# A change to a kernel

A Trainium2 kernel in raw Bass. Each change is traced through the code before it is run; then its result is given, and at the end why.

## The inputs

From the reference program:

~~~python
kernel_name = 'mk_vit_tower_cls_d1_tok_img768_r4_b87bd7'
~~~

The reference program's inputs, by name, type and shape:

~~~text
x: float32 [16, 3, 96, 96]
cls_tok: float32 [1, 1, 192]
L0_tok_W: float32 [3840, 192]
L0_tok_b: float32 [192]
L0_tok_gamma: float32 [192]
L0_tok_beta: float32 [192]
L0_attn_w_qkv: float32 [192, 576]
L0_attn_b_qkv: float32 [576]
L0_attn_w_l: float32 [12, 12]
L0_attn_b_l: float32 [12]
L0_attn_w_w: float32 [12, 12]
L0_attn_b_w: float32 [12]
L0_attn_w_proj: float32 [192, 192]
L0_attn_b_proj: float32 [192]
L0_ffn_router_w: float32 [8, 192]
L0_ffn_w1: float32 [8, 512, 192]
L0_ffn_w2: float32 [8, 192, 512]
~~~

## The kernel

This version passes the check below. Parts that the changes do not touch are left out, as marked.

~~~python
from contextlib import ExitStack
import concourse.bass as bass
from concourse import mybir
F32 = mybir.dt.float32
U32 = mybir.dt.uint32
I32 = mybir.dt.int32
ALU = mybir.AluOpType
ACT = mybir.ActivationFunctionType
AX = mybir.AxisListType
P = 128
IMAGES = 16
SIDE = 96
PATCH = 16
GRID = SIDE // PATCH
TOK = GRID * GRID + 1
T = IMAGES * TOK
TILES = -(-T // P)
TP = TILES * P
TAIL = T - (TILES - 1) * P
C = 192
HC = C // 2
HEADS = 12
DH = C // HEADS
SCALE = DH ** -0.5
EXPERTS = 8
INNER = 512
IC = INNER // P
TOPK = 2
FIRST, LAST = 0, EXPERTS - 1
ROUTED = range(1, EXPERTS - 1)
SLOTS = (TOPK * T - len(ROUTED)) // P + len(ROUTED)
GL = 3
MISS = 8192.0
WIN = PATCH + 2
KIN = 3 * WIN * WIN
KC = -(-(KIN + 1) // P)
LOADS = 4
KL = KC // LOADS
SHIFTS = 5
PAIRS = IMAGES // 2
GM = HEADS * TOK
GQ = HEADS // 3
CHK = 3 * TOK
EPS = 1e-5
STEP = 0.1
QH = 310
TILE_AFTER = {((P * (i + 1) - 1) // TOK if i < TILES - 1 else IMAGES - 1) // 2: i for i in range(TILES)}
def build(nc, pixels, patch_w, gamma, base, keep, ident, w_in, mix_l, bias_l, mix_w, bias_w,
          w_out, router, consts, w1, w2, out):
    with ExitStack() as ctx:
        def sb(name, shape, dt=F32):
            return ctx.enter_context(nc.sbuf_tensor(name, shape, dt))
        def sem(name):
            return ctx.enter_context(nc.semaphore(name))
        ps = ctx.enter_context(nc.psum_tensor("ps", [P, 8, 512], F32))
# ... lines 56 to 58 left out
        xk = early[:, 0:x_sz].rearrange("p (k t) -> p k t", k=KC)
        ws = early[:, x_sz:x_sz + KC * SHIFTS * C].rearrange("p (g s n) -> p g s n", g=LOADS, s=SHIFTS)
        ks = early[:, :].rearrange("p (c b n) -> p c b n", c=2, b=IMAGES)
        taken = [0]
        def part(size):
            taken[0] += size
            assert taken[0] <= 2 * IMAGES * GM
            return early[:, taken[0] - size:taken[0]]
# ... lines 67 to 71 left out
        ht = part(2 * INNER).rearrange("p (b i t) -> p b i t", b=2, i=IC)
        yo = part(4 * C).rearrange("p (b n) -> p b n", b=4)
        xrows = nc.dram_tensor("xrows", (SLOTS * P, C), F32, kind="Internal").ap()
        yrows = nc.dram_tensor("yrows", (SLOTS * P, C), F32, kind="Internal").ap()
        gam = sb("gam", [P, C])
        bas = sb("bas", [P, TILES, C])
        kee = sb("kee", [P, TILES])
        idn = sb("idn", [P, P])
        wqkv = sb("wqkv", [HC + 1, 2, 3 * C])
        wl = sb("wl", [HC, 2, HEADS])
        wm = sb("wm", [CHK, GQ, C])
        bw = sb("bw", [HC, 2])
# ... lines 84 to 95 left out
        ones = sb("ones", [P, P])
        h = sb("h", [P, TILES, C])
        xn = sb("xn", [P, TILES, C])
        xnt = sb("xnt", [HC + 1, 2, TP])
        xn3 = sb("xn3", [HC + 1, 2, IMAGES, CHK])
        x2t = sb("x2t", [HC, 2, TP])
        qt = sb("qt", [HC + 1, 2, TP])
        kt = sb("kt", [HC, 2, TP])
# ... lines 104 to 111 left out
        xsum = sb("xsum", [HC + 1, 2, IMAGES])
        vb = sb("vb", [HC, 2, IMAGES])
        prob = sb("prob", [P, 2, GM])
        mx = sb("mx", [P, 2, HEADS])
        sm = sb("sm", [P, 2, HEADS])
        pt = sb("pt", [CHK, 2, GQ, P])
        vs = sb("vs", [CHK, 2, 2, C])
        vw = sb("vw", [CHK, 2, 2, GQ, C])
        lg = sb("lg", [P, TILES, EXPERTS])
        pr = sb("pr", [P, TILES, EXPERTS])
# ... lines 122 to 146 left out
        wk = sb("wk", [P, 2, TILES])
# ... lines 148 to 151 left out
        ld_tok = sem("ld_tok")
        ld_att = sem("ld_att")
# ... lines 154 to 156 left out
        ones_set = sem("ones_set")
        pads_set = sem("pads_set")
        wpart = sem("wpart")
        wsum = sem("wsum")
        tok_done = sem("tok_done")
        ln_ready = sem("ln_ready")
        var_ready = sem("var_ready")
# ... lines 164 to 167 left out
        xn_ready = sem("xn_ready")
        xnt_ps = sem("xnt_ps")
        xnt_ready = sem("xnt_ready")
        x3_ready = sem("x3_ready")
        qk_ps = sem("qk_ps")
        q_ready = sem("q_ready")
        k_ready = sem("k_ready")
        xs_ready = sem("xs_ready")
        vs_ps = sem("vs_ps")
        ks_dve = sem("ks_dve")
        ks_act = sem("ks_act")
        ks_pool = sem("ks_pool")
        s_done = sem("s_done")
        v_done = sem("v_done")
        v_out = sem("v_out")
        sub_done = sem("sub_done")
        exp_done = sem("exp_done")
        den_done = sem("den_done")
        p_done = sem("p_done")
        vw0 = sem("vw0")
        vw1 = sem("vw1")
        pt_ps = sem("pt_ps")
        pt_done = sem("pt_done")
        pv_done = sem("pv_done")
# ... lines 192 to 231 left out
        def _(sp):
            for g in range(LOADS):
                sp.dma_start(ws[:, g, :, :], patch_w[g].rearrange("p (s n) -> p s n", s=SHIFTS)).then_inc(ld_w[g], 16)
            sp.dma_start(wqkv[:, :, :], w_in).then_inc(ld_att, 16)
            sp.dma_start(wl[:, :, :], mix_l).then_inc(ld_att, 16)
            sp.dma_start(bw[:, :], bias_w).then_inc(ld_att, 16)
            sp.dma_start(wm[:, :, :], mix_w).then_inc(ld_att, 16)
            sp.dma_start(wo[:, :, :], w_out).then_inc(ld_rt, 16)
            sp.dma_start(rw[:, :, :], router).then_inc(ld_rt, 16)
            sp.dma_start(con[:, :], consts).then_inc(ld_rt, 16)
            sp.wait_ge(tok_done, TILES)
            sp.dma_start(ks[HC:HC + 1, 0, :, :].rearrange("p b n -> p (b n)"), bias_l).then_inc(ld_bl, 16)
            for e in EXPERT_ORDER:
                sp.dma_start(w1s[:, e, :, :], w1[:, e, :, :]).then_inc(ld_e[e], 16)
                sp.dma_start(w2s[:, e, :, :], w2[:, e, :, :]).then_inc(ld_e[e], 16)
            sp.wait_ge(zero_set, 1)
            sp.dma_start(xrows.rearrange("(s p) n -> p s n", p=P),
                         zero[:, :].unsqueeze(1).to_broadcast([P, SLOTS, C])).then_inc(cleared, 16)
            sp.wait_ge(scattered, 16 * TOPK * TILES)
            for k in range(SLOTS // GL):
                sp.dma_start(xg[:, GL * k:GL * k + GL, :],
                             xrows[GL * P * k:GL * P * (k + 1), :].rearrange("(s p) n -> p s n", p=P)).then_inc(ld_g[k], 16)
            for s in range(SLOTS):
                sp.wait_ge(y_ready, s + 1)
                sp.dma_start(yrows[P * s:P * s + P, :], yo[:, s % 4, :]).then_inc(y_out[s % 4], 16)
            for i in range(TILES):
                n = P if i < TILES - 1 else TAIL
                sp.wait_ge(acc_done, TILES + i + 1)
                sp.dma_start(out[P * i:P * i + n, :], h[0:n, i, :]).then_inc(stored, 16)
            sp.wait_ge(stored, 16 * TILES)
        @block.gpsimd
        def _(pool):
            nc.gpsimd.memset(ones[:, :], 1.0).then_inc(ones_set, 1)
            pool.wait_ge(ones_set, 1)
            nc.gpsimd.memset(zero[:, :], 0.0).then_inc(zero_set, 1)
            for g in range(LOADS):
                pool.wait_ge(ld_w[g], 16)
                nc.gpsimd.tensor_tensor(ws[:, g, 2, :], ws[:, g, 2, :], ws[:, g, 3, :], ALU.add).then_inc(wpart, 1)
                pool.wait_ge(wpart, 2 * g + 1)
                nc.gpsimd.tensor_tensor(ws[:, g, 2, :], ws[:, g, 2, :], ws[:, g, 4, :], ALU.add).then_inc(wpart, 1)
            pool.wait_ge(xnt_ready, TILES)
            pool.wait_ge(pads_set, 4)
            for n in range(2):
                for c in range(2):
                    kk, b0 = HC + 1 - c, 8 * n
                    nc.gpsimd.tensor_copy(
                        xn3[0:kk, c, b0:b0 + 8, :].rearrange("p b (r m) -> p b r m", r=3),
                        xnt[0:kk, c, b0 * TOK:(b0 + 8) * TOK].rearrange("p (b m) -> p b m", b=8).unsqueeze(2).to_broadcast([kk, 8, 3, TOK]),
                    ).then_inc(x3_ready, 1)
            pool.wait_ge(k_ready, 2)
            pool.wait_ge(ld_att, 64)
            for g in POOL_G:
                for c in range(2):
                    scale_keys(nc.gpsimd, ks, kt, wl, c, g).then_inc(ks_pool, 1)
            for j in range(PAIRS):
                b = j % 2
                pool.wait_ge(den_done, j + 1)
                nc.gpsimd.tensor_tensor(
                    prob[:, b, :].rearrange("p (g m) -> p g m", g=HEADS), prob[:, b, :].rearrange("p (g m) -> p g m", g=HEADS),
                    sm[:, b, :].unsqueeze(2).to_broadcast([P, HEADS, TOK]), ALU.mult).then_inc(p_done, 1)
                pool.wait_ge(v_out, j + 1)
                if j >= 2:
                    pool.wait_ge(pv_done, j - 1)
                nc.gpsimd.tensor_tensor(
                    vw[:, b, 1, :, :], vs[:, b, 1, :].unsqueeze(1).to_broadcast([CHK, GQ, C]),
                    wm[:, :, :], ALU.mult).then_inc(vw1, 1)
            pool.wait_ge(cleared, 16)
            pool.wait_ge(x2_ready, TILES)
            pool.wait_ge(idx_ready, 1)
            for i in range(TILES):
                for k in range(TOPK):
                    nc.gpsimd.indirect_dma_start(
                        out=xrows, out_offset=bass.IndirectOffsetOnAxis(ap=sidx[:, k, i:i + 1], axis=0),
                        in_=xn[:, i, :], in_offset=None, bounds_check=SLOTS * P - 1, oob_is_err=False).then_inc(scattered, 16)
            for b in range(4):
                pool.wait_ge(y_out[b], 16 * len(range(b, SLOTS, 4)))
            for i in range(TILES):
                for k in range(TOPK):
                    nc.gpsimd.indirect_dma_start(
                        out=yg[:, i, k, :], out_offset=None, in_=yrows,
                        in_offset=bass.IndirectOffsetOnAxis(ap=gidx[:, k, i:i + 1], axis=0)).then_inc(back[i], 16)
            for i in range(TILES):
                pool.wait_ge(back[i], 16 * TOPK)
        @block.scalar
        def _(act):
            nc.scalar.preload_act_table_set("natural_log_exp_and_others")
            for g in range(LOADS):
                act.dma_start(xs[:, g, :], pixels[g]).then_inc(ld_x[g], 16)
            act.dma_start(gam[:, :], gamma).then_inc(ld_tok, 16)
            act.dma_start(bas[:, :, :], base).then_inc(ld_tok, 16)
            act.dma_start(kee[:, :], keep).then_inc(ld_tok, 16)
            act.dma_start(idn[:, :], ident).then_inc(ld_tok, 16)
            rounds = [0]
            def rsqrt(grp):
                a, z = grp[0], grp[-1] + 1
                rounds[0] += 1
                act.wait_ge(var_ready, rounds[0])
                nc.scalar.activation(rq[:, a:z], va[:, a:z], ACT.Ln).then_inc(ln_log, 1)
                act.wait_ge(ln_log, rounds[0])
                nc.scalar.activation(rq[:, a:z], rq[:, a:z], ACT.Exp, scale=-0.5).then_inc(rsq_ready, 1)
            for grp in GROUPS:
                rsqrt(grp)
            for n, grp in enumerate(GROUPS):
                act.wait_ge(ln_ready, n + 1)
                for i in grp:
                    nc.scalar.activation(h[:, i, :], ps[:, i, 0:C], ACT.Identity, scale=rs[:, i:i + 1],
# ... lines 338 to 340 left out
            for i in range(TILES):
                act.wait_ge(xnt_ps, i + 1)
                nc.scalar.activation(xnt[0:HC, :, P * i:P * i + P], ps[0:HC, 5 + i % 3, 0:2 * P].rearrange("p (c t) -> p c t", c=2),
                                     ACT.Copy).then_inc(xnt_ready, 1)
            for c in range(2):
                act.wait_ge(qk_ps, c + 1)
                nc.scalar.activation(qt[0:HC, c, 0:2 * QH].rearrange("p (a t) -> p a t", a=2), ps[0:HC, 2 * c:2 * c + 2, 0:QH],
                                     ACT.Copy, scale=SCALE).then_inc(q_ready, 1)
            act.wait_ge(k_ready, 2)
            act.wait_ge(ld_att, 64)
            for g in ACT_G:
                for c in range(2):
                    nc.scalar.activation(
                        ks[0:HC, c, :, g * TOK:(g + 1) * TOK], kt[:, c, 0:T].rearrange("p (b m) -> p b m", b=IMAGES),
                        ACT.Copy, scale=wl[:, c, g:g + 1]).then_inc(ks_act, 1)
            def values(j):
                act.wait_ge(v_done, j + 1)
                if j >= 2:
                    act.wait_ge(vw0, j - 1)
                    act.wait_ge(vw1, j - 1)
                nc.scalar.activation(vs[:, j % 2, :, :], ps[0:CHK, 2 + j % 2, 0:2 * C].rearrange("p (a n) -> p a n", a=2),
                                     ACT.Copy).then_inc(v_out, 1)
            def tile_t(i):
                act.wait_ge(x2t_ps, i + 1)
                nc.scalar.activation(x2t[:, :, P * i:P * i + P], ps[0:HC, 7, 0:2 * P].rearrange("p (c t) -> p c t", c=2),
                                     ACT.Copy).then_inc(x2t_ready, 1)
            def expo(j):
                act.wait_ge(sub_done, j + 1)
                nc.scalar.activation(prob[:, j % 2, :], prob[:, j % 2, :], ACT.Exp).then_inc(exp_done, 1)
            values(0)
            expo(0)
            for j in range(PAIRS):
                if j - 1 in TILE_AFTER:
                    rsqrt([TILE_AFTER[j - 1]])
                if j + 1 < PAIRS:
                    expo(j + 1)
                act.wait_ge(pt_ps, j + 1)
                if j >= 2:
                    act.wait_ge(pv_done, j - 1)
                nc.scalar.activation(pt[:, j % 2, :, :], ps[0:CHK, 4 + j % 2, :].rearrange("p (c n) -> p c n", c=GQ),
                                     ACT.Copy).then_inc(pt_done, 1)
                if j + 1 < PAIRS:
                    values(j + 1)
                if j - 1 in TILE_AFTER:
                    tile_t(TILE_AFTER[j - 1])
            rsqrt([TILES - 1])
            def hidden(n, i):
                act.wait_ge(w1_done, IC * n + i + 1)
                nc.scalar.activation(gt[:, n, i, 0:512], ps[:, i, :], ACT.Silu).then_inc(g_done, 1)
            def hidden_tail(n):
                act.wait_ge(w1t_done, n + 1)
                nc.scalar.activation(gt[:, n, :, 512:T], ps[:, 4, 0:IC * (T - 512)].rearrange("p (i t) -> p i t", i=IC),
                                     ACT.Silu).then_inc(g_done, 1)
# ... lines 394 to 397 left out
            hidden_tail(0)
            act.wait_ge(lg_ready, 1)
            nc.scalar.activation(pr[:, :, :], lg[:, :, :], ACT.Exp).then_inc(ex_ready, 1)
            for s in range(SLOTS + 1):
                if s < SLOTS:
                    act.wait_ge(hid_ps, s + 1)
                    nc.scalar.activation(hs[:, s % 2, :], ps[:, s % 2, :], ACT.Silu).then_inc(hid_ready, 1)
                if s >= 1:
                    act.wait_ge(y_ps, s)
                    if s >= 5:
                        act.wait_ge(y_out[(s - 1) % 4], 16 * ((s - 1) // 4))
                    nc.scalar.activation(yo[:, (s - 1) % 4, :], ps[:, 4 + (s - 1) % 2, 0:C], ACT.Copy).then_inc(y_ready, 1)
            for i in range(IC):
                hidden(1, i)
            hidden_tail(1)
        @block.vector
        def _(dve):
            count = [0]
            rounds = [0]
            def link(ins):
                count[0] += 1
                ins.then_inc(dchain, 1)
                dve.wait_ge(dchain, count[0])
            def stats(src, grp):
                for i in grp:
                    last = nc.vector.bn_stats(st[:, i, :], src(i))
                link(last)
                for i in grp:
                    last = nc.vector.bn_aggr(mv[:, i, :], st[:, i, :])
                link(last)
            def shift_out(grp, signal):
                a, z = grp[0], grp[-1] + 1
                nc.vector.scalar_tensor_tensor(out=nm[:, a:z], in0=mv[:, a:z, 0], scalar=-1.0, in1=rs[:, a:z],
                                               op0=ALU.mult, op1=ALU.mult).then_inc(signal, 1)
            def spread(grp):
                a, z = grp[0], grp[-1] + 1
                nc.vector.tensor_scalar(va[:, a:z], mv[:, a:z, 1], EPS, None, ALU.add).then_inc(var_ready, 1)
            def rstd(grp):
                a, z = grp[0], grp[-1] + 1
                rounds[0] += 1
                dve.wait_ge(rsq_ready, rounds[0])
                link(nc.vector.tensor_tensor(nt[:, a:z], rq[:, a:z], rq[:, a:z], ALU.mult))
                link(nc.vector.scalar_tensor_tensor(out=nt[:, a:z], in0=nt[:, a:z], scalar=-0.5, in1=va[:, a:z],
                                                    op0=ALU.mult, op1=ALU.mult))
                link(nc.vector.scalar_tensor_tensor(out=rs[:, a:z], in0=nt[:, a:z], scalar=1.5, in1=rq[:, a:z],
                                                    op0=ALU.add, op1=ALU.mult))
            nc.vector.memset(xnt[HC:HC + 1, 0, :], 1.0).then_inc(pads_set, 1)
            nc.vector.memset(qt[HC:HC + 1, 0, :], 1.0).then_inc(pads_set, 1)
            nc.vector.memset(ot[HC:HC + 1, 0, :], 1.0).then_inc(pads_set, 1)
            nc.vector.memset(ot[0:HC, :, T:TP], 0.0).then_inc(pads_set, 1)
            for g in range(LOADS):
                dve.wait_ge(ld_w[g], 16)
                link(nc.vector.tensor_tensor(ws[:, g, 0, :], ws[:, g, 0, :], ws[:, g, 1, :], ALU.add))
                dve.wait_ge(wpart, 2 * g + 2)
                nc.vector.tensor_tensor(ws[:, g, 0, :], ws[:, g, 0, :], ws[:, g, 2, :], ALU.add).then_inc(wsum, 1)
            dve.wait_ge(ld_tok, 64)
            for grp in GROUPS:
                dve.wait_ge(tok_done, grp[-1] + 1)
                stats(lambda i: ps[:, i, 0:C], grp)
                spread(grp)
# ... lines 458 to 469 left out
            for grp in GROUPS:
                rstd(grp)
                for i in grp:
                    nc.vector.tensor_scalar(xn[:, i, :], h[:, i, :], mv[:, i, 0:1], rs[:, i:i + 1],
                                            ALU.subtract, ALU.mult).then_inc(xn_ready, 1)
            for c in range(2):
                dve.wait_ge(qk_ps, 3 + c)
                nc.vector.tensor_copy(kt[:, c, 0:2 * QH].rearrange("p (a t) -> p a t", a=2),
                                      ps[0:HC, 4 + 2 * c:6 + 2 * c, 0:QH]).then_inc(k_ready, 1)
            dve.wait_ge(k_ready, 2)
            dve.wait_ge(ld_att, 64)
            for g in DVE_G:
                for c in range(2):
                    scale_keys(nc.vector, ks, kt, wl, c, g).then_inc(ks_dve, 1)
            dve.wait_ge(pads_set, 4)
            nc.vector.reduce_sum(xsum[:, 0, :], xnt[:, 0, 0:T].rearrange("p (b m) -> p b m", b=IMAGES), AX.X).then_inc(xs_ready, 1)
            nc.vector.reduce_sum(xsum[0:HC, 1, :], xnt[0:HC, 1, 0:T].rearrange("p (b m) -> p b m", b=IMAGES), AX.X).then_inc(xs_ready, 1)
            dve.wait_ge(vs_ps, 1)
            for c in range(2):
                last = nc.vector.tensor_scalar(vb[:, c, :], ps[0:HC, 6, c * IMAGES:(c + 1) * IMAGES], bw[:, c:c + 1], None, ALU.mult)
            link(last)
            def soft_a(j):
                b = j % 2
                dve.wait_ge(s_done, j + 1)
                sc = ps[:, b, 0:GM].rearrange("p (g m) -> p g m", g=HEADS)
                link(nc.vector.reduce_max(mx[:, b, :], sc, AX.X))
                if j >= 2:
                    dve.wait_ge(pt_ps, j - 1)
                nc.vector.tensor_tensor(prob[:, b, :].rearrange("p (g m) -> p g m", g=HEADS), sc,
                                        mx[:, b, :].unsqueeze(2).to_broadcast([P, HEADS, TOK]), ALU.subtract).then_inc(sub_done, 1)
            def soft_b(j):
                b = j % 2
                dve.wait_ge(exp_done, j + 1)
                link(nc.vector.reduce_sum(sm[:, b, :], prob[:, b, :].rearrange("p (g m) -> p g m", g=HEADS), AX.X))
                nc.vector.reciprocal(sm[:, b, :], sm[:, b, :]).then_inc(den_done, 1)
            def values0(j):
                b = j % 2
                dve.wait_ge(v_out, j + 1)
                if j >= 2:
                    dve.wait_ge(pv_done, j - 1)
                nc.vector.tensor_tensor(vw[:, b, 0, :, :], vs[:, b, 0, :].unsqueeze(1).to_broadcast([CHK, GQ, C]),
                                        wm[:, :, :], ALU.mult).then_inc(vw0, 1)
            def heads_out(j):
                dve.wait_ge(pv_done, j + 1)
                nc.vector.tensor_tensor(
                    ot[0:HC, :, 2 * j * TOK:2 * (j + 1) * TOK].rearrange("p c (a t) -> p c a t", a=2),
                    ps[0:HC, 6, 0:4 * TOK].rearrange("p (c a t) -> p c a t", c=2, a=2),
                    vb[:, :, 2 * j:2 * j + 2].unsqueeze(3).to_broadcast([HC, 2, 2, TOK]), ALU.add).then_inc(ot_done, 1)
            def norm2a(i):
                dve.wait_ge(pj_done, i + 1)
                nc.vector.tensor_tensor(h[:, i, :], h[:, i, :], ps[:, 7, 0:C], ALU.add).then_inc(h1_ready, 1)
                dve.wait_ge(h1_ready, i + 1)
                stats(lambda k: h[:, k, :], [i])
                spread([i])
            def norm2b(i):
                rstd([i])
                nc.vector.tensor_scalar(xn[:, i, :], h[:, i, :], mv[:, i, 0:1], rs[:, i:i + 1],
                                        ALU.subtract, ALU.mult).then_inc(x2_ready, 1)
            def choose(i):
                dve.wait_ge(lg_ps, i + 1)
                nc.vector.tensor_copy(lg[:, i, :], ps[:, 7, 0:EXPERTS]).then_inc(lg_out, 1)
                dve.wait_ge(lg_out, i + 1)
                link(nc.vector.max(top[:, i, :], lg[:, i, :]))
                link(nc.vector.max_index(tid[:, i, :], top[:, i, :], lg[:, i, :]))
            soft_a(0)
            values0(0)
            soft_b(0)
            for j in range(PAIRS):
                if j + 1 < PAIRS:
                    soft_a(j + 1)
                if j - 1 in TILE_AFTER:
                    norm2b(TILE_AFTER[j - 1])
                if j + 1 < PAIRS:
                    soft_b(j + 1)
                    values0(j + 1)
                heads_out(j)
                if j - 1 in TILE_AFTER:
                    choose(TILE_AFTER[j - 1])
# ... lines 548 to 605 left out
            def share(n, i, signal):
                rows = P if i < TILES - 1 else TAIL
                k = n * TILES + i
                dve.wait_ge(w2_done, k + 1)
                e = (FIRST, LAST)[n]
                ins = nc.vector.scalar_tensor_tensor(out=h[0:rows, i, :], in0=ps[0:rows, 4 + k % 3, 0:C], scalar=cw[0:rows, i, e:e + 1],
                                                     in1=h[0:rows, i, :], op0=ALU.mult, op1=ALU.add)
                ins.then_inc(acc_done, 1)
                if signal:
                    dve.wait_ge(acc_done, k + 1)
            def routed_share(i):
                dve.wait_ge(back[i], 16 * TOPK)
                for k in range(TOPK):
                    link(nc.vector.scalar_tensor_tensor(out=h[:, i, :], in0=yg[:, i, k, :], scalar=wk[:, k, i:i + 1],
                                                        in1=h[:, i, :], op0=ALU.mult, op1=ALU.add))
# ... lines 621 to 639 left out
        def _(pe):
            for g in range(LOADS):
                pe.wait_ge(ld_x[g], 16)
                pe.wait_ge(wsum, g + 1)
                wk = ws[:, g, 0, :].rearrange("p (k n) -> p k n", k=KL)
                for k in range(KL):
                    for i in range(TILES):
                        m = nc.tensor.matmul(ps[:, i, 0:C], xk[:, g * KL + k, P * i:P * i + P], wk[:, k, :],
                                             start=(g == 0 and k == 0), stop=(g == LOADS - 1 and k == KL - 1))
                        if g == LOADS - 1 and k == KL - 1:
                            m.then_inc(tok_done, 1)
            for i in range(TILES):
                pe.wait_ge(xn_ready, i + 1)
                if i >= 3:
                    pe.wait_ge(xnt_ready, i - 2)
                for c in range(2):
                    m = nc.tensor.transpose(ps[0:HC, 5 + i % 3, P * c:P * c + P], xn[:, i, HC * c:HC * c + HC], idn[:, :])
                m.then_inc(xnt_ps, 1)
            pe.wait_ge(ld_att, 64)
            pe.wait_ge(pads_set, 4)
            pe.wait_ge(xnt_ready, TILES)
            for n in range(4):
                for a in range(2):
                    for c in range(2):
                        kk = HC + 1 - c
                        m = nc.tensor.matmul(ps[0:HC, 2 * n + a, 0:QH], wqkv[0:kk, c, HC * n:HC * n + HC],
                                             xnt[0:kk, c, QH * a:QH * a + QH], start=(c == 0), stop=(c == 1))
                m.then_inc(qk_ps, 1)
            def scores(j):
                if j >= 2:
                    pe.wait_ge(sub_done, j - 1)
                for c in range(2):
                    kk = HC + 1 - c
                    for a in range(2):
                        img = 2 * j + a
                        m = nc.tensor.matmul(ps[64 * a:64 * a + 64, j % 2, 0:GM], qt[0:kk, c, img * TOK:img * TOK + 64],
                                             ks[0:kk, c, img, :], start=(c == 0), stop=(c == 1))
                m.then_inc(s_done, 1)
            def values(j):
                pe.wait_ge(x3_ready, 2 if j < PAIRS // 2 else 4)
                if j >= 2:
                    pe.wait_ge(v_out, j - 1)
                for a in range(2):
                    img = 2 * j + a
                    for c in range(2):
                        kk = HC + 1 - c
                        m = nc.tensor.matmul(ps[0:CHK, 2 + j % 2, C * a:C * a + C], xn3[0:kk, c, img, :], wqkv[0:kk, c, 2 * C:3 * C],
                                             start=(c == 0), stop=(c == 1))
                m.then_inc(v_done, 1)
            def turn(j):
                pe.wait_ge(p_done, j + 1)
                if j >= 2:
                    pe.wait_ge(pt_done, j - 1)
                for c in range(GQ):
                    m = nc.tensor.transpose(ps[0:CHK, 4 + j % 2, P * c:P * c + P], prob[:, j % 2, CHK * c:CHK * c + CHK], idn[:, :])
                m.then_inc(pt_ps, 1)
            def weigh(j):
                b = j % 2
                pe.wait_ge(pt_done, j + 1)
                pe.wait_ge(vw0, j + 1)
                pe.wait_ge(vw1, j + 1)
                if j >= 1:
                    pe.wait_ge(ot_done, j)
                for c in range(2):
                    for a in range(2):
                        o = (2 * c + a) * TOK
                        for q in range(GQ):
                            m = nc.tensor.matmul(ps[0:HC, 6, o:o + TOK], vw[:, b, a, q, HC * c:HC * c + HC],
                                                 pt[:, b, q, 64 * a:64 * a + TOK], start=(q == 0), stop=(q == GQ - 1))
                m.then_inc(pv_done, 1)
            def project(i):
                pe.wait_ge(ot_done, {v: k for k, v in TILE_AFTER.items()}[i] + 1)
                if i >= 1:
                    pe.wait_ge(lg_out, i)
                for c in range(2):
                    kk = HC + 1 - c
                    m = nc.tensor.matmul(ps[:, 7, 0:C], ot[0:kk, c, P * i:P * i + P], wo[0:kk, c, :], start=(c == 0), stop=(c == 1))
                m.then_inc(pj_done, 1)
            def turn2(i):
                pe.wait_ge(x2_ready, i + 1)
                for c in range(2):
                    m = nc.tensor.transpose(ps[0:HC, 7, P * c:P * c + P], xn[:, i, HC * c:HC * c + HC], idn[:, :])
                m.then_inc(x2t_ps, 1)
            def logits(i):
                pe.wait_ge(x2t_ready, i + 1)
                for c in range(2):
                    m = nc.tensor.matmul(ps[:, 7, 0:EXPERTS], x2t[:, c, P * i:P * i + P], rw[:, c, :], start=(c == 0), stop=(c == 1))
                m.then_inc(lg_ps, 1)
            pe.wait_ge(q_ready, 2)
            values(0)
            pe.wait_ge(xs_ready, 2)
            pe.wait_ge(k_ready, 2)
            for n in range(2):
                for c in range(2):
                    kk = HC + 1 - c
                    m = nc.tensor.matmul(ps[0:HC, 6, n * IMAGES:(n + 1) * IMAGES], wqkv[0:kk, c, 2 * C + HC * n:2 * C + HC * n + HC],
                                         xsum[0:kk, c, :], start=(c == 0), stop=(c == 1))
            m.then_inc(vs_ps, 1)
            pe.wait_ge(ks_dve, 2 * len(DVE_G))
            pe.wait_ge(ks_act, 2 * len(ACT_G))
            pe.wait_ge(ks_pool, 2 * len(POOL_G))
            pe.wait_ge(ld_bl, 16)
            scores(0)
            pe.wait_ge(ld_rt, 48)
            for j in range(PAIRS):
                if j + 1 < PAIRS:
                    scores(j + 1)
                if j == 0:
                    pass
                turn(j)
                if j + 1 < PAIRS:
                    values(j + 1)
                if j - 1 in TILE_AFTER:
                    turn2(TILE_AFTER[j - 1])
                weigh(j)
# ... lines 755 to 758 left out
            def up(n, i):
                e = (FIRST, LAST)[n]
                for c in range(2):
                    m = nc.tensor.matmul(ps[:, i, :], w1s[:, e, c, P * i:P * i + P], x2t[:, c, 0:512], start=(c == 0), stop=(c == 1))
                m.then_inc(w1_done, 1)
            def up_tail(n):
                e = (FIRST, LAST)[n]
                for i in range(IC):
                    for c in range(2):
                        o = (T - 512) * i
                        m = nc.tensor.matmul(ps[:, 4, o:o + T - 512], w1s[:, e, c, P * i:P * i + P], x2t[:, c, 512:T],
                                             start=(c == 0), stop=(c == 1))
                m.then_inc(w1t_done, 1)
            def down(n, i):
                rows = P if i < TILES - 1 else TAIL
                k = n * TILES + i
                if k >= 3:
                    pe.wait_ge(acc_done, k - 2)
                for q in range(IC):
                    m = nc.tensor.matmul(ps[0:rows, 4 + k % 3, 0:C], gt[:, n, q, P * i:P * i + rows], w2s[:, (FIRST, LAST)[n], q, :],
                                         start=(q == 0), stop=(q == IC - 1))
                m.then_inc(w2_done, 1)
# ... lines 781 to 791 left out
            pe.wait_ge(lg_out, TILES)
            pe.wait_ge(ones_set, 1)
            picks = om[:, :, :].rearrange("p i e -> p (i e)")
            nc.tensor.matmul(ps[:, 7, 0:TILES * EXPERTS], earlier_token, picks, start=True, stop=True)
# ... lines 796 to 806 left out
            def turn_in(s):
                pe.wait_ge(ld_g[s // GL], 16)
                if s >= 1:
                    pe.wait_ge(xgt_ready, s)
                else:
                    pe.wait_ge(acc_done, TILES)
                for c in range(2):
                    m = nc.tensor.transpose(ps[0:HC, 6, P * c:P * c + P], xg[:, s, HC * c:HC * c + HC], idn[:, :])
                m.then_inc(xg_ps, 1)
# ... lines 816 to 827 left out
            def turn_hidden(s):
                pe.wait_ge(hid_ready, s + 1)
                if s >= 2:
                    pe.wait_ge(ht_ready, s - 1)
                for q in range(IC):
                    m = nc.tensor.transpose(ps[:, 2 + s % 2, P * q:P * q + P], hs[:, s % 2, P * q:P * q + P], idn[:, :])
                m.then_inc(ht_ps, 1)
            def narrow(s):
                pe.wait_ge(ht_ready, s + 1)
                if s >= 2:
                    pe.wait_ge(y_ready, s - 1)
                for q in range(IC):
                    m = nc.tensor.matmul(ps[:, 4 + s % 2, 0:C], ht[:, s % 2, q, :],
                                         w2s[:, bass.ds(expert[s], 1), q, :].rearrange("p a n -> p (a n)"),
                                         start=(q == 0), stop=(q == IC - 1))
                m.then_inc(y_ps, 1)
# ... lines 844 to 865 left out
EXPERT_ORDER = [FIRST, *ROUTED, LAST]
CONSTS = (P, P + TILES * EXPERTS, P + TILES * EXPERTS + TILES * TILES)
CONSTS += (CONSTS[-1] + EXPERTS * EXPERTS,)
CONSTS += (CONSTS[-1] + TILES,)
CONSTS += (CONSTS[-1] + SLOTS,)
CONSTS += (CONSTS[-1] + EXPERTS,)
GROUPS = ([0, 1, 2], [3, 4])
DVE_G = range(0, 6)
ACT_G = range(6, 9)
POOL_G = range(9, 12)
def scale_keys(eng, ks, kt, wl, c, g):
    return eng.tensor_scalar(ks[0:HC, c, :, g * TOK:(g + 1) * TOK], kt[:, c, 0:T].rearrange("p (b m) -> p b m", b=IMAGES),
                             wl[:, c, g:g + 1], None, ALU.mult)
def kernel(x, cls_tok, L0_tok_W, L0_tok_b, L0_tok_gamma, L0_tok_beta, L0_attn_w_qkv, L0_attn_b_qkv, L0_attn_w_l, L0_attn_b_l,
           L0_attn_w_w, L0_attn_b_w, L0_attn_w_proj, L0_attn_b_proj, L0_ffn_router_w, L0_ffn_w1, L0_ffn_w2):
    import numpy as np
# ... lines 882 to 907 left out
    keep = keep.reshape(TILES, P).T
    def halves(w, bias=None):
        w = w.reshape(2, HC, -1).transpose(1, 0, 2)
        if bias is None:
            return w
        row = np.zeros((1, 2, w.shape[2]), np.float32)
        row[0, 0] = bias
        return np.concatenate([w, row])
# ... lines 916 to 923 left out
    arrays = {
# ... lines 925 to 928 left out
        "bias_l": np.tile(np.repeat(f(L0_attn_b_l), TOK), IMAGES)[None],
# ... lines 930 to 939 left out
    for name, a in arrays.items():
        sent[f"in_{name}"] = np.ascontiguousarray(a)
        args.append(nc.dram_tensor(f"in_{name}", a.shape, F32, kind="ExternalInput").ap())
    args.append(nc.dram_tensor("out", (T, C), F32, kind="ExternalOutput").ap())
# ... lines 944 to 947 left out
~~~

## The check

Each version is built for the chip and then run in the instruction-level simulator with its race detector on. The run must end, and the outputs must be finite and agree with the reference within bounds. A version can fail by a data race, a semaphore race, a deadlock, NaN or inf, wrong values, a read of memory that it has not written, or a refusal by the build. The simulator fills memory that was never written with NaN and refuses most reads of bytes that still belong to an earlier tile. The race detector takes semaphore waits and drains, with what follows from them, as order. Queue order serves between TensorE's matmuls and transposes, except in the row-tile case below; on another engine it does not order a compute instruction's write after an earlier compute instruction's read, whatever the distance. It also counts as data races, when nothing orders them, two engines on one PSUM bank and 32-partition quadrant, reads included; two matmuls from different row tiles of one tiling mode into one bank and quadrant; and two Pool instructions in which different Q7 cores both read or both write the same 16 partitions, the cores being counted from each operand's start partition. A wait on an engine's compute instruction covers its earlier compute instructions. Most reads of SBUF or PSUM bytes last written under another tensor's name are refused, padding included.

## Change 1, to the kernel above

~~~diff
--- before.py
+++ after.py
@@ -72,6 +72,7 @@
         ht = part(2 * INNER).rearrange("p (b i t) -> p b i t", b=2, i=IC)
         yo = part(4 * C).rearrange("p (b n) -> p b n", b=4)
         xrows = nc.dram_tensor("xrows", (SLOTS * P, C), F32, kind="Internal").ap()
+        vrows = nc.dram_tensor("vrows", (T, C), F32, kind="Internal").ap()
         yrows = nc.dram_tensor("yrows", (SLOTS * P, C), F32, kind="Internal").ap()
         gam = sb("gam", [P, C])
         bas = sb("bas", [P, TILES, C])
@@ -97,7 +98,8 @@
         h = sb("h", [P, TILES, C])
         xn = sb("xn", [P, TILES, C])
         xnt = sb("xnt", [HC + 1, 2, TP])
-        xn3 = sb("xn3", [HC + 1, 2, IMAGES, CHK])
+        vn = sb("vn", [P, TILES, C])
+        v3 = sb("v3", [CHK, IMAGES, C])
         x2t = sb("x2t", [HC, 2, TP])
         qt = sb("qt", [HC + 1, 2, TP])
         kt = sb("kt", [HC, 2, TP])
@@ -115,7 +117,6 @@
         mx = sb("mx", [P, 2, HEADS])
         sm = sb("sm", [P, 2, HEADS])
         pt = sb("pt", [CHK, 2, GQ, P])
-        vs = sb("vs", [CHK, 2, 2, C])
         vw = sb("vw", [CHK, 2, 2, GQ, C])
         lg = sb("lg", [P, TILES, EXPERTS])
         pr = sb("pr", [P, TILES, EXPERTS])
@@ -168,7 +169,6 @@
         xn_ready = sem("xn_ready")
         xnt_ps = sem("xnt_ps")
         xnt_ready = sem("xnt_ready")
-        x3_ready = sem("x3_ready")
         qk_ps = sem("qk_ps")
         q_ready = sem("q_ready")
         k_ready = sem("k_ready")
@@ -176,16 +176,15 @@
         vs_ps = sem("vs_ps")
         ks_dve = sem("ks_dve")
         ks_act = sem("ks_act")
-        ks_pool = sem("ks_pool")
         s_done = sem("s_done")
-        v_done = sem("v_done")
-        v_out = sem("v_out")
+        vn_ps = sem("vn_ps")
+        vn_ready = sem("vn_ready")
+        v_sent = sem("v_sent")
+        v_back = sem("v_back")
         sub_done = sem("sub_done")
         exp_done = sem("exp_done")
-        den_done = sem("den_done")
         p_done = sem("p_done")
-        vw0 = sem("vw0")
-        vw1 = sem("vw1")
+        vw_done = sem("vw_done")
         pt_ps = sem("pt_ps")
         pt_done = sem("pt_done")
         pv_done = sem("pv_done")
@@ -241,6 +240,13 @@
             sp.dma_start(con[:, :], consts).then_inc(ld_rt, 16)
             sp.wait_ge(tok_done, TILES)
             sp.dma_start(ks[HC:HC + 1, 0, :, :].rearrange("p b n -> p (b n)"), bias_l).then_inc(ld_bl, 16)
+            for i in range(TILES):
+                n = P if i < TILES - 1 else TAIL
+                sp.wait_ge(vn_ready, i + 1)
+                sp.dma_start(vrows[P * i:P * i + n, :], vn[0:n, i, :]).then_inc(v_sent, 16)
+            sp.wait_ge(v_sent, 16 * TILES)
+            for r in range(3):
+                sp.dma_start(v3[TOK * r:TOK * r + TOK, :, :], vrows.rearrange("(b m) n -> m b n", m=TOK)).then_inc(v_back, 16)
             for e in EXPERT_ORDER:
                 sp.dma_start(w1s[:, e, :, :], w1[:, e, :, :]).then_inc(ld_e[e], 16)
                 sp.dma_start(w2s[:, e, :, :], w2[:, e, :, :]).then_inc(ld_e[e], 16)
@@ -269,32 +275,15 @@
                 nc.gpsimd.tensor_tensor(ws[:, g, 2, :], ws[:, g, 2, :], ws[:, g, 3, :], ALU.add).then_inc(wpart, 1)
                 pool.wait_ge(wpart, 2 * g + 1)
                 nc.gpsimd.tensor_tensor(ws[:, g, 2, :], ws[:, g, 2, :], ws[:, g, 4, :], ALU.add).then_inc(wpart, 1)
-            pool.wait_ge(xnt_ready, TILES)
-            pool.wait_ge(pads_set, 4)
-            for n in range(2):
-                for c in range(2):
-                    kk, b0 = HC + 1 - c, 8 * n
-                    nc.gpsimd.tensor_copy(
-                        xn3[0:kk, c, b0:b0 + 8, :].rearrange("p b (r m) -> p b r m", r=3),
-                        xnt[0:kk, c, b0 * TOK:(b0 + 8) * TOK].rearrange("p (b m) -> p b m", b=8).unsqueeze(2).to_broadcast([kk, 8, 3, TOK]),
-                    ).then_inc(x3_ready, 1)
-            pool.wait_ge(k_ready, 2)
+            pool.wait_ge(v_back, 48)
             pool.wait_ge(ld_att, 64)
-            for g in POOL_G:
-                for c in range(2):
-                    scale_keys(nc.gpsimd, ks, kt, wl, c, g).then_inc(ks_pool, 1)
             for j in range(PAIRS):
-                b = j % 2
-                pool.wait_ge(den_done, j + 1)
-                nc.gpsimd.tensor_tensor(
-                    prob[:, b, :].rearrange("p (g m) -> p g m", g=HEADS), prob[:, b, :].rearrange("p (g m) -> p g m", g=HEADS),
-                    sm[:, b, :].unsqueeze(2).to_broadcast([P, HEADS, TOK]), ALU.mult).then_inc(p_done, 1)
-                pool.wait_ge(v_out, j + 1)
                 if j >= 2:
                     pool.wait_ge(pv_done, j - 1)
-                nc.gpsimd.tensor_tensor(
-                    vw[:, b, 1, :, :], vs[:, b, 1, :].unsqueeze(1).to_broadcast([CHK, GQ, C]),
-                    wm[:, :, :], ALU.mult).then_inc(vw1, 1)
+                for a in range(2):
+                    nc.gpsimd.tensor_tensor(
+                        vw[:, j % 2, a, :, :], v3[:, 2 * j + a, :].unsqueeze(1).to_broadcast([CHK, GQ, C]),
+                        wm[:, :, :], ALU.mult).then_inc(vw_done, 1)
             pool.wait_ge(cleared, 16)
             pool.wait_ge(x2_ready, TILES)
             pool.wait_ge(idx_ready, 1)
@@ -342,24 +331,24 @@
                 act.wait_ge(xnt_ps, i + 1)
                 nc.scalar.activation(xnt[0:HC, :, P * i:P * i + P], ps[0:HC, 5 + i % 3, 0:2 * P].rearrange("p (c t) -> p c t", c=2),
                                      ACT.Copy).then_inc(xnt_ready, 1)
+            def act_scale(c, g):
+                nc.scalar.activation(
+                    ks[0:HC, c, :, g * TOK:(g + 1) * TOK], kt[:, c, 0:T].rearrange("p (b m) -> p b m", b=IMAGES),
+                    ACT.Copy, scale=wl[:, c, g:g + 1]).then_inc(ks_act, 1)
+            for i in range(TILES):
+                act.wait_ge(vn_ps, i + 1)
+                nc.scalar.activation(vn[:, i, :], ps[:, V_BANKS[i], 0:C], ACT.Copy).then_inc(vn_ready, 1)
+            act.wait_ge(k_ready, 1)
+            act.wait_ge(ld_att, 64)
+            for g in ACT_G:
+                act_scale(0, g)
             for c in range(2):
-                act.wait_ge(qk_ps, c + 1)
+                act.wait_ge(qk_ps, 3 + c)
                 nc.scalar.activation(qt[0:HC, c, 0:2 * QH].rearrange("p (a t) -> p a t", a=2), ps[0:HC, 2 * c:2 * c + 2, 0:QH],
                                      ACT.Copy, scale=SCALE).then_inc(q_ready, 1)
             act.wait_ge(k_ready, 2)
-            act.wait_ge(ld_att, 64)
             for g in ACT_G:
-                for c in range(2):
-                    nc.scalar.activation(
-                        ks[0:HC, c, :, g * TOK:(g + 1) * TOK], kt[:, c, 0:T].rearrange("p (b m) -> p b m", b=IMAGES),
-                        ACT.Copy, scale=wl[:, c, g:g + 1]).then_inc(ks_act, 1)
-            def values(j):
-                act.wait_ge(v_done, j + 1)
-                if j >= 2:
-                    act.wait_ge(vw0, j - 1)
-                    act.wait_ge(vw1, j - 1)
-                nc.scalar.activation(vs[:, j % 2, :, :], ps[0:CHK, 2 + j % 2, 0:2 * C].rearrange("p (a n) -> p a n", a=2),
-                                     ACT.Copy).then_inc(v_out, 1)
+                act_scale(1, g)
             def tile_t(i):
                 act.wait_ge(x2t_ps, i + 1)
                 nc.scalar.activation(x2t[:, :, P * i:P * i + P], ps[0:HC, 7, 0:2 * P].rearrange("p (c t) -> p c t", c=2),
@@ -367,7 +356,6 @@
             def expo(j):
                 act.wait_ge(sub_done, j + 1)
                 nc.scalar.activation(prob[:, j % 2, :], prob[:, j % 2, :], ACT.Exp).then_inc(exp_done, 1)
-            values(0)
             expo(0)
             for j in range(PAIRS):
                 if j - 1 in TILE_AFTER:
@@ -379,8 +367,6 @@
                     act.wait_ge(pv_done, j - 1)
                 nc.scalar.activation(pt[:, j % 2, :, :], ps[0:CHK, 4 + j % 2, :].rearrange("p (c n) -> p c n", c=GQ),
                                      ACT.Copy).then_inc(pt_done, 1)
-                if j + 1 < PAIRS:
-                    values(j + 1)
                 if j - 1 in TILE_AFTER:
                     tile_t(TILE_AFTER[j - 1])
             rsqrt([TILES - 1])
@@ -473,14 +459,15 @@
                     nc.vector.tensor_scalar(xn[:, i, :], h[:, i, :], mv[:, i, 0:1], rs[:, i:i + 1],
                                             ALU.subtract, ALU.mult).then_inc(xn_ready, 1)
             for c in range(2):
-                dve.wait_ge(qk_ps, 3 + c)
+                dve.wait_ge(qk_ps, 1 + c)
                 nc.vector.tensor_copy(kt[:, c, 0:2 * QH].rearrange("p (a t) -> p a t", a=2),
                                       ps[0:HC, 4 + 2 * c:6 + 2 * c, 0:QH]).then_inc(k_ready, 1)
-            dve.wait_ge(k_ready, 2)
-            dve.wait_ge(ld_att, 64)
-            for g in DVE_G:
-                for c in range(2):
-                    scale_keys(nc.vector, ks, kt, wl, c, g).then_inc(ks_dve, 1)
+                dve.wait_ge(k_ready, 1 + c)
+                if c == 0:
+                    dve.wait_ge(ld_att, 64)
+                for g in DVE_G:
+                    nc.vector.tensor_scalar(ks[0:HC, c, :, g * TOK:(g + 1) * TOK], kt[:, c, 0:T].rearrange("p (b m) -> p b m", b=IMAGES),
+                                            wl[:, c, g:g + 1], None, ALU.mult).then_inc(ks_dve, 1)
             dve.wait_ge(pads_set, 4)
             nc.vector.reduce_sum(xsum[:, 0, :], xnt[:, 0, 0:T].rearrange("p (b m) -> p b m", b=IMAGES), AX.X).then_inc(xs_ready, 1)
             nc.vector.reduce_sum(xsum[0:HC, 1, :], xnt[0:HC, 1, 0:T].rearrange("p (b m) -> p b m", b=IMAGES), AX.X).then_inc(xs_ready, 1)
@@ -500,15 +487,10 @@
             def soft_b(j):
                 b = j % 2
                 dve.wait_ge(exp_done, j + 1)
-                link(nc.vector.reduce_sum(sm[:, b, :], prob[:, b, :].rearrange("p (g m) -> p g m", g=HEADS), AX.X))
-                nc.vector.reciprocal(sm[:, b, :], sm[:, b, :]).then_inc(den_done, 1)
-            def values0(j):
-                b = j % 2
-                dve.wait_ge(v_out, j + 1)
-                if j >= 2:
-                    dve.wait_ge(pv_done, j - 1)
-                nc.vector.tensor_tensor(vw[:, b, 0, :, :], vs[:, b, 0, :].unsqueeze(1).to_broadcast([CHK, GQ, C]),
-                                        wm[:, :, :], ALU.mult).then_inc(vw0, 1)
+                pb = prob[:, b, :].rearrange("p (g m) -> p g m", g=HEADS)
+                link(nc.vector.reduce_sum(sm[:, b, :], pb, AX.X))
+                link(nc.vector.reciprocal(sm[:, b, :], sm[:, b, :]))
+                nc.vector.tensor_tensor(pb, pb, sm[:, b, :].unsqueeze(2).to_broadcast([P, HEADS, TOK]), ALU.mult).then_inc(p_done, 1)
             def heads_out(j):
                 dve.wait_ge(pv_done, j + 1)
                 nc.vector.tensor_tensor(
@@ -532,7 +514,6 @@
                 link(nc.vector.max(top[:, i, :], lg[:, i, :]))
                 link(nc.vector.max_index(tid[:, i, :], top[:, i, :], lg[:, i, :]))
             soft_a(0)
-            values0(0)
             soft_b(0)
             for j in range(PAIRS):
                 if j + 1 < PAIRS:
@@ -541,7 +522,6 @@
                     norm2b(TILE_AFTER[j - 1])
                 if j + 1 < PAIRS:
                     soft_b(j + 1)
-                    values0(j + 1)
                 heads_out(j)
                 if j - 1 in TILE_AFTER:
                     choose(TILE_AFTER[j - 1])
@@ -642,12 +622,12 @@
                 pe.wait_ge(ld_x[g], 16)
                 pe.wait_ge(wsum, g + 1)
                 wk = ws[:, g, 0, :].rearrange("p (k n) -> p k n", k=KL)
-                for k in range(KL):
-                    for i in range(TILES):
-                        m = nc.tensor.matmul(ps[:, i, 0:C], xk[:, g * KL + k, P * i:P * i + P], wk[:, k, :],
-                                             start=(g == 0 and k == 0), stop=(g == LOADS - 1 and k == KL - 1))
-                        if g == LOADS - 1 and k == KL - 1:
-                            m.then_inc(tok_done, 1)
+                order = [(k, i) for k in range(KL) for i in range(TILES)] if g < LOADS - 1 else [(k, i) for i in range(TILES) for k in range(KL)]
+                for k, i in order:
+                    m = nc.tensor.matmul(ps[:, i, 0:C], xk[:, g * KL + k, P * i:P * i + P], wk[:, k, :],
+                                         start=(g == 0 and k == 0), stop=(g == LOADS - 1 and k == KL - 1))
+                    if g == LOADS - 1 and k == KL - 1:
+                        m.then_inc(tok_done, 1)
             for i in range(TILES):
                 pe.wait_ge(xn_ready, i + 1)
                 if i >= 3:
@@ -658,7 +638,17 @@
             pe.wait_ge(ld_att, 64)
             pe.wait_ge(pads_set, 4)
             pe.wait_ge(xnt_ready, TILES)
-            for n in range(4):
+            for i in range(TILES):
+                for c in range(2):
+                    kk = HC + 1 - c
+                    m = nc.tensor.matmul(ps[:, V_BANKS[i], 0:C], xnt[0:kk, c, P * i:P * i + P], wqkv[0:kk, c, 2 * C:3 * C],
+                                         start=(c == 0), stop=(c == 1))
+                m.then_inc(vn_ps, 1)
+            for n in (2, 3, 0, 1):
+                if n == 2:
+                    pe.wait_ge(vn_ready, 2)
+                if n == 0:
+                    pe.wait_ge(vn_ready, TILES)
                 for a in range(2):
                     for c in range(2):
                         kk = HC + 1 - c
@@ -675,17 +665,6 @@
                         m = nc.tensor.matmul(ps[64 * a:64 * a + 64, j % 2, 0:GM], qt[0:kk, c, img * TOK:img * TOK + 64],
                                              ks[0:kk, c, img, :], start=(c == 0), stop=(c == 1))
                 m.then_inc(s_done, 1)
-            def values(j):
-                pe.wait_ge(x3_ready, 2 if j < PAIRS // 2 else 4)
-                if j >= 2:
-                    pe.wait_ge(v_out, j - 1)
-                for a in range(2):
-                    img = 2 * j + a
-                    for c in range(2):
-                        kk = HC + 1 - c
-                        m = nc.tensor.matmul(ps[0:CHK, 2 + j % 2, C * a:C * a + C], xn3[0:kk, c, img, :], wqkv[0:kk, c, 2 * C:3 * C],
-                                             start=(c == 0), stop=(c == 1))
-                m.then_inc(v_done, 1)
             def turn(j):
                 pe.wait_ge(p_done, j + 1)
                 if j >= 2:
@@ -696,8 +675,7 @@
             def weigh(j):
                 b = j % 2
                 pe.wait_ge(pt_done, j + 1)
-                pe.wait_ge(vw0, j + 1)
-                pe.wait_ge(vw1, j + 1)
+                pe.wait_ge(vw_done, 2 * j + 2)
                 if j >= 1:
                     pe.wait_ge(ot_done, j)
                 for c in range(2):
@@ -726,7 +704,6 @@
                     m = nc.tensor.matmul(ps[:, 7, 0:EXPERTS], x2t[:, c, P * i:P * i + P], rw[:, c, :], start=(c == 0), stop=(c == 1))
                 m.then_inc(lg_ps, 1)
             pe.wait_ge(q_ready, 2)
-            values(0)
             pe.wait_ge(xs_ready, 2)
             pe.wait_ge(k_ready, 2)
             for n in range(2):
@@ -737,18 +714,13 @@
             m.then_inc(vs_ps, 1)
             pe.wait_ge(ks_dve, 2 * len(DVE_G))
             pe.wait_ge(ks_act, 2 * len(ACT_G))
-            pe.wait_ge(ks_pool, 2 * len(POOL_G))
             pe.wait_ge(ld_bl, 16)
             scores(0)
             pe.wait_ge(ld_rt, 48)
             for j in range(PAIRS):
                 if j + 1 < PAIRS:
                     scores(j + 1)
-                if j == 0:
-                    pass
                 turn(j)
-                if j + 1 < PAIRS:
-                    values(j + 1)
                 if j - 1 in TILE_AFTER:
                     turn2(TILE_AFTER[j - 1])
                 weigh(j)
@@ -869,13 +841,10 @@
 CONSTS += (CONSTS[-1] + TILES,)
 CONSTS += (CONSTS[-1] + SLOTS,)
 CONSTS += (CONSTS[-1] + EXPERTS,)
-GROUPS = ([0, 1, 2], [3, 4])
-DVE_G = range(0, 6)
-ACT_G = range(6, 9)
-POOL_G = range(9, 12)
-def scale_keys(eng, ks, kt, wl, c, g):
-    return eng.tensor_scalar(ks[0:HC, c, :, g * TOK:(g + 1) * TOK], kt[:, c, 0:T].rearrange("p (b m) -> p b m", b=IMAGES),
-                             wl[:, c, g:g + 1], None, ALU.mult)
+GROUPS = ([0, 1], [2, 3], [4])
+DVE_G = range(0, 7)
+ACT_G = range(7, HEADS)
+V_BANKS = (0, 1, 2, 3, 4)
 def kernel(x, cls_tok, L0_tok_W, L0_tok_b, L0_tok_gamma, L0_tok_beta, L0_attn_w_qkv, L0_attn_b_qkv, L0_attn_w_l, L0_attn_b_l,
            L0_attn_w_w, L0_attn_b_w, L0_attn_w_proj, L0_attn_b_proj, L0_ffn_router_w, L0_ffn_w1, L0_ffn_w2):
     import numpy as np
~~~

### Trace

1. Hunks in order.
- DRAM `vrows` (592 x 192) added; `vn`, `v3` replace `xn3`, `vs` in SBUF.
- Semaphores `x3_ready`, `ks_pool`, `v_done`, `v_out`, `den_done`, `vw0`, `vw1` go; `vn_ps`, `vn_ready`, `v_sent`, `v_back`, `vw_done` come.
- SP stores `vn` to `vrows` and loads `v3` three times.
- Pool loses the xn3 copies, key scaling, softmax multiply; it makes both halves of `vw`.
- ACT copies V from `ps[:, V_BANKS[i], 0:C]`, then scales keys c=0, copies q, scales keys c=1; `values` goes.
- DVE copies k at `qk_ps` 1 and 2, scales 7 heads, and does the softmax multiply.
- PE: last token load goes tile by tile; V matmuls into `V_BANKS`; q/k order becomes (2, 3, 0, 1) with waits on `vn_ready`; `values` goes; `weigh` waits on `vw_done`.
- `GROUPS` has three groups; `DVE_G`, `ACT_G`, `V_BANKS` are set.

2. Space. `vn` adds 5*192*4 = 3840 bytes and `v3` 16*192*4 = 12288. `xn3` frees 2*16*111*4 = 14208 and `vs` 3072. The sum shrinks by 1152 bytes, so space is not a concern.

3. Token matmuls. For g = 3 the order is tile 0 with all k, then tile 1, and so on. `tok_done` still rises once per tile, in tile order, at k == KL-1. `start` is set at g = 0, k = 0 only, once per bank. DVE `wait_ge(tok_done, grp[-1] + 1)` with groups ending at 1, 3, 4 asks for 2, 4, 5, which are tiles 0-1, 2-3, 4. DVE reading bank 0 while PE writes bank 4 is on different banks. The middle part of this stage on DVE and ACT is left out.

4. V matmuls, entry. PE has waited `xnt_ready` >= 5. Could banks 0 to 4 still be read as token sums? ACT's h activations and DVE's statistics precede `xn_ready`, through `rstd` and the `xn` write that reads h; the printed chain `xn_ready` -> transposes -> `xnt_ready` orders them before. Banks 5 to 7 were read by ACT for `xnt`, and `xnt_ready` 5 covers those reads. So all eight banks are free here.

5. V matmuls, exit. `V_BANKS = (0, 1, 2, 3, 4)`: i = 0 goes to bank 0, i = 2 to bank 2, i = 4 to bank 4, each with one `vn_ps`. ACT: `act.wait_ge(vn_ps, i + 1)`, reads `ps[:, V_BANKS[i], 0:C]`, increments `vn_ready`. Values 1 and 2 mean banks 0 and 1 are drained; 5 means bank 4 is drained.

6. The q/k loop. `for n in (2, 3, 0, 1)`, writing `ps[0:HC, 2 * n + a, 0:QH]`:
- n = 2: waits `vn_ready` >= 2, writes banks 4 and 5.
- n = 3: no wait, banks 6 and 7.
- n = 0: waits `vn_ready` >= 5, banks 0 and 1.
- n = 1: banks 2 and 3.
Is bank 4 free at n = 2? It holds V of tile 4, written by PE just before. ACT's reads of banks 2, 3, 4 are copies 3, 4, 5, and the wait asks only for two. After copy 1 completes `vn_ready` is 2, and PE issues a `start=True` matmul into `ps[0:96, 4, 0:310]`, partitions 0-95, columns 0-309, over the V columns 0-191. ACT's read `ps[:, 4, 0:C]` waits only for `vn_ps` >= 5, already met by then or soon after.

7. Does something else order those two? PE's next wait on `vn_ready` is at n == 0, after the write. `ld_att`, `pads_set` and `xnt_ready` were all met before the V matmuls. ACT has no wait on `qk_ps` until after all five copies, and a wait there would place the write before the read anyway, not after it. So ACT's read of bank 4 and PE's write of bank 4, quadrants 0 to 2, have no order either way. The Trainium skill's PSUM page says that a TensorE write and a ScalarE access on one bank and quadrant at once collide, and asks for a guard by bank and quadrant. Beyond the collision, tile 4's V (tokens 512-591) could be overwritten by keys before it is copied. This is a data race on every schedule, since the missing order does not depend on timing.

8. k copies. n = 2 and 3 raise `qk_ps` to 1 and 2; DVE `wait_ge(qk_ps, 1 + c)` reads banks 4-5 then 6-7, which matches. ACT takes `qk_ps` 3 and 4 for banks 0-1 and 2-3, also matching. DVE's own `k_ready` 1 + c wait precedes scaling half c; ACT waits 1 for c = 0 and 2 for c = 1. Counts `ks_dve` 14 and `ks_act` 10 meet PE's `2 * len(...)`.

9. V round trip. SP waits `vn_ready` i + 1, stores 128 rows (80 for i = 4), five DMAs to 80. It waits `v_sent` >= 80, the full sum, so every store has landed before the loads. Each `v3` load writes partitions 37r to 37r+36, and Pool waits 48, again the full sum. All 111 partitions of `v3` are written. `vn` rows are all written by ACT.

10. Pool `vw`. For j >= 2 it waits `pv_done` j - 1, freeing slot j % 2; `weigh` waits `vw_done` 2j + 2, so j = 0 asks 2 and j = 7 asks 16. Operands are SBUF at start partition 0, legal for Pool; neighbouring instructions write different `vw` halves and each core reads its own partitions.

11. Softmax on DVE. In `soft_b` the sum and reciprocal are linked before the multiply. The next use of `sm[:, b]` two pairs later follows links in `soft_a(j+1)`, which cover the earlier multiply. `prob` is rewritten after `pt_ps` j - 1, which comes after `p_done`. `turn` waits `p_done`. This closes.

12. Later banks. `scores(0)` writes bank 0 after `q_ready` 2; the bias-sum matmul writes bank 6 after `k_ready` 2; `turn` writes banks 4-5 after that. These are clear.

13. Weighing. The only fault found is the one of step 6: `pe.wait_ge(vn_ready, 2)` frees banks 0 and 1 while n = 2 writes bank 4, whose V tile is freed only at 5. No deadlock appears, since PE and ACT both progress. Wrong values might follow as well, but the unordered bank 4 pair is reported first. The forecast is a data race in PSUM.

Verdict before the run: it fails with a data race (chance of passing: 3 in 100).

### Result

The version failed with a data race.

~~~text
PsumBankConflict: PSUM bank conflict (core 0): Activation READ(ps) and the earlier PE WRITE(ps) both use PSUM bank 4, partitions 0-31, and nothing orders them: the earlier instruction is PE instruction #62 and engine Activation is only synchronized with PE instructions through #60.
Prior Instruction I-1152 :  PE Matmult out=[dt.float32@ps_set+2048:[[4096, 96], [1, 310]]] in=[dt.float32@xnt_set+640:[[1280, 96], [1, 310]], dt.float32@wqkv_set+768:[[1152, 96], [1, 96]]] start_tensor_calc=False stop_tensor_calc=True tile_size=(128, 128) tile_position=(0, 0) 
Current Instruction I-323 : ACT Activation wait:S[vn_ps]>=5 out=[dt.float32@vn_set+768:[[960, 128], [1, 192]]] in=[dt.float32@ps_set+2048:[[4096, 128], [1, 192]], 0, 1, 0] func=ActivationFunctionType.Copy  update:S[vn_ready]++1
~~~

## Trying a fix

Step 6 found it: the `vn_ps` >= 5 copy reads bank 4 (`ps_set+2048`), against PE #62, the 96 x 310 key matmul of n = 2; Activation knows PE only through #60. Reordering `V_BANKS` makes `vn_ready` >= 2 release banks 4 and 5, keeping the early key start.

~~~diff
--- before.py
+++ after.py
@@ -845,5 +845,5 @@
 DVE_G = range(0, 7)
 ACT_G = range(7, HEADS)
-V_BANKS = (0, 1, 2, 3, 4)
+V_BANKS = (4, 5, 0, 1, 2)
 def kernel(x, cls_tok, L0_tok_W, L0_tok_b, L0_tok_gamma, L0_tok_beta, L0_attn_w_qkv, L0_attn_b_qkv, L0_attn_w_l, L0_attn_b_l,
            L0_attn_w_w, L0_attn_b_w, L0_attn_w_proj, L0_attn_b_proj, L0_ffn_router_w, L0_ffn_w1, L0_ffn_w2):
~~~

Copies 1 and 2 now drain banks 4 and 5 before n = 2; n = 3 uses banks 6 and 7, free since `xnt_ready` 5; `vn_ready` 5 covers banks 0 to 2 before n = 0 and n = 1. V newly enters bank 5, whose transposes ACT has drained. Counts and space stay. The remaining risk is a later fault, in the V round trip or in left-out lines, that this race hid. Chance of passing: 90 in 100.

The patched version passed the check.

The run confirms that the bank 4 race is gone and that the check finds no other fault of change 1 behind it; the patched version was not run on a chip. The patch cures the fault: it adds no wait, gives up no part of the change, and keys n = 2 and 3 still need only two V copies. Raising the wait before n = 2 to `TILES` would also order the pair, but would give up that overlap.

## Why change 1 failed

The deciding rule is that two engines on one PSUM bank and quadrant need an order. It comes from the message and the Trainium skill's PSUM page, which records `PSUM_COLLISION` and wrong reads. Before the change no V stood in banks 4 to 7, which the keys use: `values` used banks 2 and 3 after `q_ready` 2, and the key matmuls entered banks drained by `xnt_ready`.

A chip could also copy keys in place of V for tile 4, since the matmul overwrites columns 0 to 309 (not run).

The trace in hindsight. Steps 6 and 7 decided it, and the forecast held for the real cause. One count in step 6 slips: it numbers the reads of banks 2, 3 and 4 as copies 3, 4 and 5, and by that count `vn_ready` is 2 after copy 2, not after copy 1.

Recounted and right: 1152 bytes saved, 14 and 10 key increments, a tail of 80 rows, 48 and 80 for the DMA waits. Step 4 rests partly on left-out lines, as step 3 notes for that stage.

The first result settled the bank 4 doubt only. The patched version keeps the round trip through `vrows` and the softmax on DVE as change 1 wrote them, so its pass supports steps 9 to 11 as far as the check reaches. Wrong V values, raised in step 7, were not shown by either run.

To carry over. When a change gives PSUM banks new tenants or reorders the next writer, list for each bank which copy drains it and compare that copy's count with the semaphore value waited for before the bank's first new write.
